# A change to a kernel

A Trainium2 kernel in raw Bass. Each change is traced through the code before it is run; then its result is given, and at the end why.

## The inputs

From the reference program:

~~~python
kernel_name = 'mk_xattn_seq_d1_seqx_r4_6362f5'
~~~

The reference program's inputs, by name, type and shape:

~~~text
x: float32 [16, 112, 320]
ctx_768: float32 [16, 375, 192]
L0_xattn_n1_g: float32 [320]
L0_xattn_n1_b: float32 [320]
L0_xattn_q1: float32 [320, 320]
L0_xattn_k1: float32 [320, 320]
L0_xattn_v1: float32 [320, 320]
L0_xattn_o1_w: float32 [320, 320]
L0_xattn_o1_b: float32 [320]
L0_xattn_n2_g: float32 [320]
L0_xattn_n2_b: float32 [320]
L0_xattn_q2: float32 [320, 320]
L0_xattn_k2: float32 [192, 320]
L0_xattn_v2: float32 [192, 320]
L0_xattn_o2_w: float32 [320, 320]
L0_xattn_o2_b: float32 [320]
L0_xattn_n3_g: float32 [320]
L0_xattn_n3_b: float32 [320]
L0_xattn_ff_w1: float32 [320, 2560]
L0_xattn_ff_b1: float32 [2560]
L0_xattn_ff_w2: float32 [1280, 320]
L0_xattn_ff_b2: float32 [320]
~~~

## The kernel

This version passes the check below. Parts that the changes do not touch are left out, as marked.

~~~python
from contextlib import ExitStack
import concourse.bass as bass
from concourse import mybir
ALU = mybir.AluOpType
ACT = mybir.ActivationFunctionType
AX = mybir.AxisListType
F32 = mybir.dt.float32
F32R = mybir.dt.float32r
BF16 = mybir.dt.bfloat16
B, N, D = 16, 112, 320
H, DH = 20, 16
CTX, J = 192, 375
JP = J + 1
F = 4 * D
PAIRS = B // 2
T = 2 * N
HG = H // 4
JT, JW = 3, J // 3
# ... lines 19 to 24 left out
PASSES_D = [(0, 0, 128), (1, 0, 128), (0, 1, 128), (2, 2, 128), (3, 2, 128), (2, 3, 128),
# ... lines 26 to 29 left out
def r32(ap):
    return ap.bitcast(F32R)
# ... lines 32 to 38 stand in the diff
            k += offset * self.per
        return p * self.per + (k + self.lead)
# ... lines 41 to 46 left out
class Ring:
    def __init__(self, ctx, nc, name, banks, parts):
        self.ready = Signal(ctx, nc, name + "_ready", 0)
        self.used = [Signal(ctx, nc, f"{name}_used{i}", 0) for i in range(len(banks))]
# ... lines 51 to 56 left out
    def number(self, at, name, every=1):
# ... lines 58 to 66 left out
    def wait_free(self, eng, at, name):
        u = self.used[self.slot(at, name)]
        eng.wait_ge(u.sem, self.number(at, name, len(self.banks)) + u.lead)
    def wait_used(self, eng, at, name):
        u = self.used[self.slot(at, name)]
        eng.wait_ge(u.sem, self.number(at, name, len(self.banks)) + (1 + u.lead))
    def wait_ready(self, eng, at, name):
        eng.wait_ge(self.ready.sem, self.number(at, name) + (1 + self.ready.lead))
    def release(self, ins, at, name):
        ins.then_inc(self.used[self.slot(at, name)].sem, 1)
def build(nc, x, ctx_t, q1, k1, v1, o1, q2, k2, v2, o2, w1, w2, ln_cols, b1_cols, bias_rows, ident, out):
    top = ExitStack()
    with top:
# ... lines 80 to 82 left out
        q2_scr = dram("q2_scr", [PAIRS, 3, D, T], BF16)
        k2_scr = dram("k2_scr", [B, 3, D, JP], BF16)
        v2_scr = dram("v2_scr", [B, JW, JT * H * VW], F32)
        x1_scr = dram("x1_scr", [B, N, D], F32)
        def sbt(ctx, name, shape, dt=F32):
            return ctx.enter_context(nc.sbuf_tensor(name, shape, dt))
        ps = top.enter_context(nc.psum_tensor("ps", [128, 8, 512], F32))
# ... lines 90 to 96 left out
        def load_weights(sp, W, chunks, which):
            for i in which:
                kind, sources, w, c0, n = chunks[i]
                raw = W.raw[i]
                if i >= 2:
                    sp.wait_ge(W.lo.sem, i - 1)
                for src, at, m in sources:
                    if kind == "d":
                        views = [(raw[:, 0:2, at:at + m], src[0:256].rearrange("(k p) m -> p k m", p=128)),
                                 (raw[0:64, 2, at:at + m], src[256:320]), (raw[64:128, 2, at:at + m], src[256:320])]
                    elif kind == "c":
                        views = [(raw[:, 0, at:at + m], src[0:128]), (raw[0:64, 1, at:at + m], src[128:192]),
                                 (raw[64:128, 1, at:at + m], src[128:192])]
                    else:
                        flat = raw[:].rearrange("p a b -> p (a b)")[:, 0:n * D].rearrange("p (k m) -> p k m", m=D)
                        views = [(flat, src[c0 * 128:(c0 + n) * 128].rearrange("(k p) m -> p k m", p=128))]
                    for dst, s in views:
                        sp.dma_start(dst, s).then_inc(W.loaded[i].sem, 16)
        def split_hi(eng, copy, W, chunks, which):
            for i in which:
                kind, sources, w, c0, n = chunks[i]
                raw = W.raw[i]
                eng.wait_ge(W.loaded[i].sem, 16 * len(sources) * (1 if kind == "f" else 3))
# ... lines 120 to 126 left out
                ins.then_inc(W.hi.sem, 1)
        def split_lo(eng, W, chunks, which):
            for i in which:
                kind, _, w, c0, n = chunks[i]
                raw = W.raw[i]
                eng.wait_ge(W.hi.sem, i + 1)
# ... lines 133 to 142 left out
                ins.then_inc(W.lo.sem, 1)
        def ln_stats(dve, L, n, p, s, src, batches):
            for b in batches:
                ins = dve.bn_stats(n.stats[:, b, :], src[:, b, :])
            ins.then_inc(n.stats_done.sem, 1)
            dve.wait_ge(n.stats_done.sem, n.stats_done.at(p, s + 1))
            dve.memset(L.tick[:], 0.0)
            for b in batches:
                ins = dve.bn_aggr(n.mv[:, b, :], n.stats[:, b, :])
            ins.then_inc(n.aggr_done.sem, 1)
        def ln_scale(dve, L, n, p, s, src, batches):
            dve.wait_ge(n.rstd_done.sem, n.rstd_done.at(p, s + 1))
            for b in batches:
                ins = dve.tensor_scalar(L.z[:, b, 0:D], src[:, b, :], n.mv[:, b, 0:1], n.rstd[:, b:b + 1],
                                        ALU.subtract, ALU.mult)
            ins.then_inc(n.z_done.sem, 1)
        def ln_rstd(pool, n, p, s, batches):
            c = slice(batches[0], batches[-1] + 1)
            pool.wait_ge(n.aggr_done.sem, n.aggr_done.at(p, s + 1))
            pool.tensor_tensor(n.ve[:, c], n.mv[:, c, 1], epsc[:, c], ALU.add).then_inc(n.var_done.sem, 1)
            pool.wait_ge(n.var_done.sem, n.var_done.at(p, s + 1))
            pool.tensor_tensor(n.rstd[:, c], n.ve[:, c], neghalf[:, c], ALU.pow).then_inc(n.rstd_done.sem, 1)
        def turned(uses):
            return list(zip(uses, [(0, 1), (2,)] if len(uses) == 2 else [(0,), (1,), (2,)]))
        def ln_turn(pe, L, n, p, at, uses):
            pe.wait_ge(n.z_done.sem, n.z_done.at(p, n.z_done.per))
            for use, tiles in turned(uses):
                L.dense.wait_free(pe, at, use)
                for i, kt in enumerate(tiles):
                    for b in range(2):
                        c = i * T + b * N
                        mm = pe.transpose(ps[:, L.dense.bank(at, use), c:c + N], L.z[:, b, 128 * kt:128 * kt + 128], eye[0:N, 0:N])
                mm.then_inc(L.dense.ready.sem, 1)
        def ln_hi(act, L, n, at, uses, hT, which=None):
            for use, tiles in turned(uses) if which is None else [turned(uses)[i] for i in which]:
                L.dense.wait_ready(act, at, use)
                bank = L.dense.bank(at, use)
                for i, kt in enumerate(tiles):
                    if kt < 2:
                        ins = act.activation(r32(hT[:, 2 * kt, :]), ps[:, bank, i * T:i * T + T], ACT.Identity,
                                             scale=lnc[:, n.norm, kt, 0:1], bias=lnc[:, n.norm, kt, 1:2])
                    else:
                        for half in range(2):
                            ins = act.activation(r32(hT[64 * half:64 * half + 64, 4, :]), ps[0:64, bank, 0:T], ACT.Identity,
                                                 scale=lnc[0:64, n.norm, 2, 0:1], bias=lnc[0:64, n.norm, 2, 1:2])
                ins.then_inc(n.h_hi.sem, 1)
        def ln_whole(dve, L, n, p, at, uses):
            for u, (use, tiles) in enumerate(turned(uses)):
                dve.wait_ge(n.h_hi.sem, n.h_hi.at(p, u + 1))
                for i, kt in enumerate(tiles):
                    rows = min(128, D - 128 * kt)
                    ins = dve.tensor_scalar(L.h[0:rows, kt, :], ps[0:rows, L.dense.bank(at, use), i * T:i * T + T],
                                            lnc[0:rows, n.norm, kt, 0:1], lnc[0:rows, n.norm, kt, 1:2], ALU.mult, ALU.add)
                L.dense.release(ins, at, use)
        def ln_lo(pool, L, n, at, uses, hT):
            for use, tiles in turned(uses):
                L.dense.wait_used(pool, at, use)
                for kt in tiles:
                    rows = min(128, D - 128 * kt)
                    ins = pool.tensor_tensor(r32(hT[0:rows, 2 * kt + 1, :]), L.h[0:rows, kt, :], hT[0:rows, 2 * kt, :], ALU.subtract)
            ins.then_inc(n.h_lo.sem, 1)
        def part_first(act, L, p, at, u, use, rows, cols, stored):
            L.dense.wait_ready(act, at, use)
            st = L.stored[u % len(L.stored)]
            act.wait_ge(st.sem, st.at(p, stored))
            act.copy(L.parts[u % len(L.stored)][0:rows, 0, 0:cols], ps[0:rows, L.dense.bank(at, use), 0:cols])\
               .then_inc(L.part0.sem, 1)
        def part_second(act, L, p, at, u, use, rows, cols, stored):
            L.dense.wait_used(act, at, use)
            act.copy(L.parts[u % len(L.stored)][0:rows, 1, 0:cols], L.rest[u % len(L.stored)][0:rows, 0:cols])\
               .then_inc(L.part1.sem, 1)
        def parts_act(act, L, p, at, units):
            for i, unit in enumerate(units):
                part_first(act, L, p, at, *unit)
                if i:
                    part_second(act, L, p, at, *units[i - 1])
            part_second(act, L, p, at, *units[-1])
        def parts_dve(dve, L, p, at, units):
            for u, use, rows, cols, _ in units:
                dve.wait_ge(L.part0.sem, L.part0.at(p, u + 1))
                dve.wait_ge(L.part2.sem, L.part2.at(p, u + 1 - len(L.stored)))
                slot = u % len(L.stored)
                ins = dve.tensor_tensor(L.rest[slot][0:rows, 0:cols], ps[0:rows, L.dense.bank(at, use), 0:cols],
                                        L.parts[slot][0:rows, 0, 0:cols], ALU.subtract)
                L.dense.release(ins, at, use)
        def parts_pool(pool, L, p, units):
            for u, _, rows, cols, _ in units:
                pool.wait_ge(L.part1.sem, L.part1.at(p, u + 1))
                slot = u % len(L.stored)
                pool.tensor_tensor(L.parts[slot][0:rows, 2, 0:cols], L.rest[slot][0:rows, 0:cols],
                                   L.parts[slot][0:rows, 1, 0:cols], ALU.subtract).then_inc(L.part2.sem, 1)
        def store_parts(sp, L, p, u, rows, tiles, cols, dst):
            slot = u % len(L.stored)
            sp.wait_ge(L.part2.sem, L.part2.at(p, u + 1))
            for c in range(3):
                src = L.parts[slot][0:rows, c, 0:tiles * cols]
                if tiles > 1:
                    src = src.rearrange("p (m t) -> p m t", m=tiles)
                    d = dst[c].rearrange("a (m p) t -> p (a m) t", p=128)
                else:
                    d = dst[c].rearrange("a p t -> p (a t)")
                sp.dma_start(d, src).then_inc(L.stored[slot].sem, 16)
# ... lines 245 to 247 left out
        def max_dve(dve, L, p, m, heads, b, h0, width):
# ... lines 249 to 252 left out
            dve.tensor_reduce(L.mx[:, b, h0:h0 + heads], src, AX.X, ALU.max).then_inc(L.max_used.sem, 1)
# ... lines 254 to 260 left out
        def negmax_turn(pe, L, p, b, bank, wait_free, ready):
            pe.wait_ge(L.nm_done.sem, L.nm_done.at(p, b + 1))
            wait_free(pe)
            pe.transpose(ps[:, bank, 0:N], L.nm[:, b, :], eye[0:N, 0:N]).then_inc(ready.sem, 1)
# ... lines 265 to 313 left out
        def tail_divide(dve, L, p, b, at):
            for half, (use, h0, heads) in enumerate([(f"t{b}a", 0, 16), (f"t{b}b", 16, 4)]):
                L.dense.wait_ready(dve, at, use)
                src = ps[0:N, L.dense.bank(at, use), 0:heads * 32].rearrange("p (h c) -> p h c", c=32)
                dve.reciprocal(L.rsum[:, h0:h0 + heads], src[:, :, DH]).then_inc(L.rsum_done.sem, 1)
# ... lines 319 to 358 left out
        def cols_product(pe, L, at, use, xT, w, blocks, passes):
            L.dense.wait_free(pe, at, use)
            width = xT.shape[2]
            for j, (w0, m) in enumerate(blocks):
                for i, (xs, ws, rows) in enumerate(passes):
                    mm = pe.matmul(ps[0:m, L.dense.bank(at, use), j * width:j * width + width], r32(w[0:rows, ws, w0:w0 + m]),
                                   r32(xT[0:rows, xs, :]), start=i == 0, stop=i == len(passes) - 1)
            mm.then_inc(L.dense.ready.sem, 1)
        def common(ctx, tag, dense_parts, parts_per, slots, slot_stores, maxima, banks, tiles, part_cols):
# ... lines 368 to 373 left out
            def norm(number, calls, uses=2):
                n = Norm()
                n.norm = number
                name = f"ln{number}_"
                n.stats_done = sig(name + "stats_done", calls)
                n.aggr_done = sig(name + "aggr_done", calls)
                n.var_done = sig(name + "var_done", calls)
                n.rstd_done = sig(name + "rstd_done", calls)
                n.z_done = sig(name + "z_done", calls)
                n.h_hi = sig(name + "h_hi", uses)
                n.h_lo = sig(name + "h_lo", 1)
                n.stats = sbt(ctx, tag + name + "stats", [N, 2, 6])
                n.mv = sbt(ctx, tag + name + "mv", [N, 2, 2])
                n.ve = sbt(ctx, tag + name + "ve", [N, 2])
                n.rstd = sbt(ctx, tag + name + "rstd", [N, 2])
                return n
            L.sig, L.norm = sig, norm
            L.st_banks, L.max_banks, L.pv_banks, dense_banks = banks
            L.dense = Ring(ctx, nc, tag + "_dense", dense_banks, dense_parts)
            L.signals += [L.dense.ready, *L.dense.used]
            L.part0 = sig("part0", parts_per)
            L.part1 = sig("part1", parts_per)
            L.part2 = sig("part2", parts_per, slots)
            L.stored = [Signal(ctx, nc, f"{tag}_stored{i}", slot_stores) for i in range(slots)]
            L.signals += L.stored
# ... lines 399 to 417 left out
            L.h = sbt(ctx, tag + "_h", [128, KT, T])
            L.hT = sbt(ctx, tag + "_hT", [128, 6, T])
            L.parts = [sbt(ctx, f"{tag}_parts{i}", [128, 3, part_cols], BF16) for i in range(slots)]
            L.rest = [sbt(ctx, f"{tag}_rest{i}", [128, part_cols]) for i in range(slots)]
            L.qs = sbt(ctx, tag + "_qs", [STACK + 2, H, T], BF16)
            L.mx = sbt(ctx, tag + "_mx", [N, 2, H])
            L.nm_hi = sbt(ctx, tag + "_nm_hi", [N, 2, H], BF16)
            L.nm = sbt(ctx, tag + "_nm", [N, 2, 128])
# ... lines 426 to 430 left out
            L.onT = sbt(ctx, tag + "_onT", [128, 6, N])
# ... lines 432 to 438 stand in the diff
        def load_x(sp, L, n, before, src):
            if before is not None:
                sp.wait_ge(n.z_done.sem, n.z_done.at(before, 1))
            sp.dma_start(L.x[:], src.rearrange("b n d -> n b d")).then_inc(L.x_loaded.sem, 16)
# ... lines 443 to 450 left out
        wqo = sbt(top, "wqo", [128, 5, 2 * D])
# ... lines 452 to 454 left out
        with ExitStack() as ctx:
# ... lines 456 to 466 stand in the diff
                return g + (g > TURN)
# ... lines 468 to 474 left out
            chunks = [("d", [(q1, 0, D), (k1, D, D)], wqk, 0, 2 * D),
                      ("d", [(v1, 0, D), (o1, D, D)], wvo, 0, 2 * D),
                      ("c", [(k2, 0, D), (v2, D, D)], wkv, 0, 2 * D),
                      ("d", [(q2, 0, D), (o2, D, D)], wqo, 0, 2 * D)]
            chunks += [("d", [(w1[:, c:c + 2 * D], 0, 2 * D)], wf1, c, 2 * D) for c in range(0, 2 * F, 2 * D)]
            chunks += [("f", [(w2, 0, D)], wf2, 0, 6), ("f", [(w2, 0, D)], wf2, 6, FT - 6)]
            FIRST, REST = range(3), range(3, len(chunks))
            W = Weights()
            W.raw = [(raw_first if i in FIRST else raw_rest)[(i - 3) % 2] for i in range(len(chunks))]
            W.loaded = [Signal(ctx, nc, f"w_loaded{i}", 0, 0) for i in range(len(chunks))]
            W.hi = Signal(ctx, nc, "w_hi", 0, 0)
            W.lo = Signal(ctx, nc, "w_lo", 0, 0)
            ks = sbt(ctx, "a_ks", [STACK + 2, H, T], BF16)
# ... lines 488 to 490 left out
            vc = sbt(ctx, "vc", [JW, 2, JT, H * VW])
            init_done = Signal(ctx, nc, "init_done", 0, 0)
            ks_ones = Signal(ctx, nc, "ks_ones", 0, 0)
# ... lines 494 to 496 left out
            stack_loaded = L.sig("stack_loaded", 16 * 12)
# ... lines 498 to 503 stand in the diff
                @block.sync
                def _(sp):
                    load_x(sp, L, ln1, None, x[0:2])
# ... lines 507 to 511 left out
                    def load_ctx(c):
                        for dst, lo, hi in ((ctxr[:, 0, 0:J], 0, 128), (ctxr[0:64, 1, 0:J], 128, CTX), (ctxr[64:128, 1, 0:J], 128, CTX)):
                            sp.dma_start(dst, c[:, lo:hi].rearrange("a c t -> c (a t)")).then_inc(ctx_loaded.sem, 16)
                    def store_qk(s, row, units):
                        for u, tiles, r0 in [((0, 2, 0), (1, 2, 256), (2, 1, 512))[u] for u in units]:
                            store_parts(sp, L, s, u, 128, tiles, T,
# ... lines 518 to 535 left out
                    def store_values(at, b, row):
                        L.dense.wait_used(sp, at, f"c{b}v2")
                        sp.dma_start(v2_scr[bass.ds(row, 1)].rearrange("a p c -> p (a c)"),
                                     vc[:, b].rearrange("p t c -> p (t c)")).then_inc(vc_stored[b].sem, 16)
# ... lines 540 to 543 left out
                    store_values(("pro", 0), 0, 0)
# ... lines 545 to 547 left out
                    def body(p, at):
                        stage = at[0] != "last"
# ... lines 550 to 552 left out
                        else:
                            load_weights(sp, W, chunks, REST[:1])
                        store_keys(p, 1, range(2, 3), 2 * p + 1)
# ... lines 556 to 561 stand in the diff
                        if stage:
                            sp.wait_ge(ctx_lo.sem, ctx_lo.at((p, 1), 1))
# ... lines 564 to 566 left out
                        if stage:
# ... lines 568 to 570 left out
                            sp.wait_ge(L.st_ready.sem, L.st_ready.at(p, 2 * HG))
                            wait_stored((p, 1), 96)
# ... lines 573 to 579 stand in the diff
                            load_xb(sp, L, x[bass.ds(2 * p + 2, 2)])
                    with sp.Fori(0, PAIRS - 2) as p:
# ... lines 582 to 589 stand in the diff
                        ln_turn(pe, L, ln1, s, at, ("h0", "h1", "h2"))
                    def stage_qk(s, at, i):
                        if i == 0:
                            pe.wait_ge(ln1.h_lo.sem, ln1.h_lo.at(s, 1))
                        blocks = ([(0, 128), (128, 128)], [(256, 128), (384, 128)], [(512, 128)])[i]
                        cols_product(pe, L, at, f"qk{i}", L.hT, wqk, blocks, PASSES_D)
                    def stage_v(at, b):
                        rows_product(pe, L, at, f"v{b}", L.hT, b * N, N, wvo, 0, PASSES_D)
                    def context(p, at, b, i):
                        if i == 0:
                            pe.wait_ge(ctx_lo.sem, ctx_lo.at(p, b + 1))
                        if i < KT:
                            cols_product(pe, L, at, CONTEXT[b][i], ctxT, wkv, [(128 * i, min(128, D - 128 * i))], PASSES_C)
# ... lines 603 to 617 left out
                    stage_norm(0, ("pro", 0))
                    pe.wait_ge(W.lo.sem, 1)
                    for i in range(3):
                        stage_qk(0, ("pro", 0), i)
                    pe.wait_ge(W.lo.sem, 2)
                    for b in range(2):
                        stage_v(("pro", 0), b)
                    pe.wait_ge(W.lo.sem, 3)
                    for i in range(6):
                        context(0, ("pro", 0), 0, i)
                    for i in range(2):
                        context(0, ("pro", 0), 1, i)
                    def body(p, at):
# ... lines 631 to 636 stand in the diff
                        for g in range(2 * HG):
                            group_max(p, g)
# ... lines 639 to 647 left out
                                context((p, 1), at, 0, i)
                        pe.wait_ge(ks_ones.sem, 1)
# ... lines 650 to 655 stand in the diff
                                tail_turn(pe, L, p, 0, at)
                                if stage:
# ... lines 658 to 678 left out
                def _(act):
# ... lines 680 to 682 left out
                    def context_values(p, at, b, tiles):
                        act.wait_ge(vc_stored[b].sem, vc_stored[b].at(p, 0))
                        for jt in tiles:
                            L.dense.wait_ready(act, at, f"c{b}v{jt}")
                            ins = act.copy(vc[:, b, jt].rearrange("p (h c) -> p h c", c=VW)[:, :, 0:DH],
                                           ps[0:JW, L.dense.bank(at, f"c{b}v{jt}"), 0:D].rearrange("p (h d) -> p h d", d=DH))
                            L.dense.release(ins, at, f"c{b}v{jt}")
# ... lines 690 to 696 left out
                    split_hi(act, act.copy, W, chunks, range(1))
                    ln_hi(act, L, ln1, ("pro", 0), ("h0", "h1", "h2"), L.hT)
                    split_hi(act, act.copy, W, chunks, range(1, 3))
                    context_hi(0, 0)
                    parts_act(act, L, 0, ("pro", 0), units_qk)
                    for b in range(2):
                        stage_values(("pro", 0), b)
                    parts_act(act, L, 0, ("pro", 0), units_k2[0])
                    context_values(0, ("pro", 0), 0, range(JT))
                    context_hi(0, 1)
                    parts_act(act, L, 0, ("pro", 0), units_k2[1][:2])
                    def body(p, at):
# ... lines 709 to 714 stand in the diff
                            context_hi((p, 1), 0)
                            parts_act(act, L, (p, 1), at, units_qk)
                        else:
# ... lines 718 to 733 stand in the diff
                            if g == HG + 2:
                                tail_hi(act, L, p, 0, at)
# ... lines 736 to 738 left out
                        if stage:
                            stage_values(at, 1)
                            part_first(act, L, (p, 1), at, *units_k2[1][0])
                        tail_hi(act, L, p, 1, at)
                        if stage:
                            part_second(act, L, (p, 1), at, *units_k2[1][0])
                            parts_act(act, L, (p, 1), at, units_k2[1][1:2])
                    with act.Fori(0, PAIRS - 2) as p:
# ... lines 747 to 750 left out
                def _(dve):
# ... lines 752 to 754 left out
                    dve.wait_ge(L.x_loaded.sem, L.x_loaded.at(0, 16))
                    ln_stats(dve, L, ln1, 0, 0, L.x, range(2))
                    ln_scale(dve, L, ln1, 0, 0, L.x, range(2))
                    split_lo(dve, W, chunks, range(1))
                    ln_whole(dve, L, ln1, 0, ("pro", 0), ("h0", "h1", "h2"))
                    split_lo(dve, W, chunks, range(1, 3))
                    parts_dve(dve, L, 0, ("pro", 0), units_qk)
                    dve.wait_ge(L.x_loaded.sem, L.x_loaded.at(1, 16))
                    ln_stats(dve, L, ln1, 1, 0, L.x, range(2))
                    parts_dve(dve, L, 0, ("pro", 0), units_k2[0])
                    ln_scale(dve, L, ln1, 1, 0, L.x, range(2))
                    parts_dve(dve, L, 0, ("pro", 0), units_k2[1][:2])
                    dve.memset(ks[STACK:STACK + 2], 1.0).then_inc(ks_ones.sem, 1)
                    def body(p, at):
# ... lines 769 to 774 stand in the diff
                            if g % HG == HG - 1:
                                negmax_dve(dve, L, p, g // HG, max_slot(g) + 1)
                            if g == TURN:
                                rows(p, 0)
                            if stage and g in (5, 7):
                                parts_dve(dve, L, (p, 1), at, [units_qk[(g - 5) // 2]])
                        rows(p, 1)
                        if stage:
                            parts_dve(dve, L, (p, 1), at, units_qk[2:])
# ... lines 784 to 796 stand in the diff
                        tail_add(dve, L, p, 0, at)
                        if not stage:
                            split(REST[3:4])
                        tail_divide(dve, L, p, 1, at)
                        if stage:
                            parts_dve(dve, L, (p, 1), at, units_k2[1][:1])
                        tail_lo(dve, L, p, 1, at)
                        if stage:
                            parts_dve(dve, L, (p, 1), at, units_k2[1][1:2])
# ... lines 806 to 819 left out
                def _(pool):
# ... lines 821 to 831 left out
                    ln_rstd(pool, ln1, 0, 0, range(2))
                    ln_lo(pool, L, ln1, ("pro", 0), ("h0", "h1", "h2"), L.hT)
                    context_lo(0, 0)
                    parts_pool(pool, L, 0, units_qk)
                    ln_rstd(pool, ln1, 1, 0, range(2))
                    parts_pool(pool, L, 0, units_k2[0])
                    context_lo(0, 1)
                    parts_pool(pool, L, 0, units_k2[1][:2])
                    def body(p, at):
# ... lines 841 to 855 stand in the diff
                        body(p, ("loop", p))
                    body(PAIRS - 2, ("late", PAIRS - 2))
                    body(PAIRS - 1, ("last", PAIRS - 1))
        with ExitStack() as ctx:
            BODY = ["f0", "f1", "f2", "f3", "nm0", "f4", "f5", "f6", "nm1", "f7", "h0", "h1", "t0a", "t0b", "q0", "t0c", "q1",
# ... lines 861 to 867 stand in the diff
            ln2, ln3 = L.norm(1, 1), L.norm(2, 2)
            BK_ACC = 2
            h3T = sbt(ctx, "h3T", [128, 6, T])
            x3b = sbt(ctx, "x3b", [N, 2, D])
            gl = sbt(ctx, "gl", [128, 2, T])
            uf = sbt(ctx, "uf", [128, 2, T])
            UR = 5
# ... lines 875 to 880 stand in the diff
            v_loaded = [L.sig(f"v_loaded{b}", 16) for b in range(2)]
# ... lines 882 to 888 left out
            units_q = [(0, "q0", 128, 2 * T, 0), (1, "q1", 64, T, 0)]
# ... lines 890 to 899 left out
            with nc.Block() as block:
                @block.sync
                def _(sp):
                    def load_keys(b, row):
                        load_stack(sp, kc[b], K_PARTS, [k2_scr[bass.ds(row, 1), c] for c in range(3)], k_loaded[b].sem)
                    def load_values(b, row):
                        sp.dma_start(vc[b][:].rearrange("p t c -> p (t c)"),
                                     v2_scr[bass.ds(row, 1)].rearrange("a p c -> p (a c)")).then_inc(v_loaded[b].sem, 16)
                    def store_q(s, row):
                        store_parts(sp, L, s, 0, 128, 2, T, [q2_scr[bass.ds(row, 1), c, 0:256] for c in range(3)])
                        store_parts(sp, L, s, 1, 64, 1, T, [q2_scr[bass.ds(row, 1), c, 256:D] for c in range(3)])
                    def load_q(s, row):
                        for st in L.stored:
                            sp.wait_ge(st.sem, st.at(s, 48))
                        load_stack(sp, L.qs, Q_PARTS, [q2_scr[bass.ds(row, 1), c] for c in range(3)], q_loaded.sem)
# ... lines 915 to 927 stand in the diff
                        for b in range(2):
                            negmax_send(sp, L, b, lambda e: L.dense.wait_used(e, at, f"nm{b}"))
                        if stage:
                            sp.wait_ge(L.st_ready.sem, L.st_ready.at(p, HG * JT))
                            load_keys(0, 2 * p + 2)
                            sp.wait_ge(L.pv_done.sem, L.pv_done.at(p, HG))
                            load_values(0, 2 * p + 2)
                            store_q((p, 1), p + 1)
                            sp.wait_ge(L.st_ready.sem, L.st_ready.at(p, 2 * HG * JT))
                            load_q((p, 1), p + 1)
                            load_keys(1, 2 * p + 3)
                            sp.wait_ge(L.pv_done.sem, L.pv_done.at(p, 2 * HG))
                            load_values(1, 2 * p + 3)
                            L.dense.wait_used(sp, at, "o1")
# ... lines 942 to 946 left out
                    sp.wait_ge(out_stored.sem, out_stored.at(PAIRS, 0))
                @block.tensor
                def _(pe):
# ... lines 950 to 968 left out
                    def feed_down(q, t):
# ... lines 970 to 972 left out
                        for b in range(2):
                            for n, (us, ws) in enumerate([(0, 0), (1, 0), (0, 1)]):
# ... lines 975 to 981 left out
                    def stage_norm(s, at):
                        ln_turn(pe, L, ln2, s, at, ("h0", "h1"))
                    def stage_q(s, at, i):
# ... lines 985 to 993 stand in the diff
                        pe.wait_ge(k_loaded[0].sem, k_loaded[0].at(p, 96))
                        for i in range(EARLY + 1):
# ... lines 996 to 998 left out
                            if fed:
                                if i == 0:
                                    pe.wait_ge(ln3.h_lo.sem, ln3.h_lo.at(q, 1))
# ... lines 1002 to 1047 left out
                    pe.wait_ge(ln3.h_lo.sem, ln3.h_lo.at(PAIRS - 1, 1))
# ... lines 1049 to 1053 left out
                def _(act):
                    def gelu(q, at, i):
# ... lines 1056 to 1058 left out
                        act.activation(gl[:, i % 2, :], ps[:, L.dense.bank(at, f"f{i}"), T:2 * T], ACT.Gelu,
# ... lines 1060 to 1063 left out
                        act.copy(r32(uT[:, i % UR, 0, :]), uf[:, i % 2, :]).then_inc(u_hi.sem, 1)
                    def feed(q, at, i):
# ... lines 1066 to 1073 stand in the diff
                            for i in range(EARLY + 2):
                                feed(q, at, i)
                            upper(q, at, EARLY + 1)
                        for g in range(2 * HG):
                            exp_act(act, L, p, g, JT, JW)
# ... lines 1079 to 1082 left out
                            if stage:
                                if g in (3, 4):
                                    ln_hi(act, L, ln2, at, ("h0", "h1"), L.hT, [g - 3])
# ... lines 1086 to 1103 left out
                def _(dve):
# ... lines 1105 to 1109 left out
                    def gate(q, at, i):
                        dve.wait_ge(gelu_done.sem, gelu_done.at(q, i + 1))
                        dve.wait_ge(u_lo.sem, u_lo.at(q, i - 1))
                        ins = dve.scalar_tensor_tensor(out=uf[:, i % 2, :], in0=ps[:, L.dense.bank(at, f"f{i}"), 0:T],
# ... lines 1114 to 1118 left out
                        for b in range(2):
                            dve.tensor_tensor(x3b[:, b], ps[0:N, BK_ACC + b, 0:D], x3b[:, b], ALU.add).then_inc(acc_used.sem, 1)
# ... lines 1121 to 1131 stand in the diff
                            if i == 4:
                                negmax_dve(dve, L, p, 0, H)
# ... lines 1134 to 1143 left out
                        if stage:
                            dve.wait_ge(L.x_loaded.sem, L.x_loaded.at((p, 1), 16))
# ... lines 1146 to 1156 left out
                        L.dense.wait_used(dve, at, "o0")
# ... lines 1158 to 1164 left out
                        L.dense.wait_used(dve, at, "o1")
# ... lines 1166 to 1173 left out
                    for i in range(FT):
                        gate(PAIRS - 1, ("epi", PAIRS), i)
                    add_out(PAIRS - 1)
                @block.gpsimd
                def _(pool):
                    def residual(q, last):
                        pool.wait_ge(out_stored.sem, out_stored.at(last, 16))
                        pool.tensor_tensor(x3b[:], L.xo[:], brow[:, 2:3, :].broadcast_to([N, 2, D]), ALU.add).then_inc(x3b_done.sem, 1)
                    def lower(q, tiles):
                        for i in tiles:
# ... lines 1184 to 1193 stand in the diff
                    def body(p, at, fed, stage):
                        q = before(p)
# ... lines 1196 to 1200 left out
                        if stage:
                            ln_rstd(pool, ln2, (p, 1), 0, range(2))
                            ln_lo(pool, L, ln2, at, ("h0", "h1"), L.hT)
                            parts_pool(pool, L, (p, 1), units_q)
                        ln_rstd(pool, ln3, p, 0, range(1))
# ... lines 1206 to 1239 left out
~~~

## The check

Each version is built for the chip and then run in the instruction-level simulator with its race detector on. The run must end, and the outputs must be finite and agree with the reference within bounds. A version can fail by a data race, a semaphore race, a deadlock, NaN or inf, wrong values, a read of memory that it has not written, or a refusal by the build. The simulator fills memory that was never written with NaN and refuses most reads of bytes that still belong to an earlier tile. The race detector takes semaphore waits and drains, with what follows from them, as order. Queue order serves between TensorE's matmuls and transposes, except in the row-tile case below; on another engine it does not order a compute instruction's write after an earlier compute instruction's read, whatever the distance. It also counts as data races, when nothing orders them, two engines on one PSUM bank and 32-partition quadrant, reads included; two matmuls from different row tiles of one tiling mode into one bank and quadrant; and two Pool instructions in which different Q7 cores both read or both write the same 16 partitions, the cores being counted from each operand's start partition. A wait on an engine's compute instruction covers its earlier compute instructions. Most reads of SBUF or PSUM bytes last written under another tensor's name are refused, padding included.

## Change 1, to the kernel above

~~~diff
--- before.py
+++ after.py
@@ -32,7 +32,7 @@
 class Signal:
     def __init__(self, ctx, nc, name, per, lead=1):
         self.sem = ctx.enter_context(nc.semaphore(name))
-        self.per, self.lead = per, lead
+        self.per, self.lead, self.given = per, lead, 0
     def at(self, p, k):
         if isinstance(p, tuple):
             p, offset = p
@@ -432,7 +432,7 @@
             return L
         def begin(eng, L):
             for s in L.signals:
-                eng.sem_inc(s.sem, s.lead)
+                eng.sem_inc(s.sem, s.lead + s.given)
             eng.memset(ps[:, L.pv_banks[0]:L.pv_banks[-1] + 1, 0:N], 0.0)
             eng.memset(L.z[:], 0.0)
             eng.memset(L.nm[:], 0.0)
@@ -456,11 +456,12 @@
             CONTEXT = [[f"c{b}{kind}{m}" for kind in "kv" for m in range(3)] for b in range(2)]
             BODY = ["h0", "h1", "h2", "c1k2", "c1v0", "c1v1", "c1v2", "qk0", "qk1", "qk2", "c0k0", "c0k1", "c0k2", "c0v0",
                     "c0v1", "c0v2", "t0a", "t0b", "v0", "t0c", "o0", "t1a", "t1b", "v1", "c1k0", "t1c", "c1k1", "o1"]
+            LAST = ["h0", "h1", "h2", "c1k2", "c1v0", "c1v1", "c1v2", "q0", "q1", "t0a", "t0b", "t0c", "o0", "t1a", "t1b", "t1c", "o1"]
             STAGE = ["h0", "h1", "h2", "qk0", "qk1", "qk2", "v0", "v1"] + CONTEXT[0] + CONTEXT[1][0:2]
             L = common(ctx, "a", [("pro", STAGE, 0, 1), ("loop", BODY, 0, PAIRS - 2),
-                                  ("late", BODY, PAIRS - 2, 1), ("last", [n for n in BODY if n not in STAGE], PAIRS - 1, 1)],
+                                  ("late", BODY, PAIRS - 2, 1), ("last", LAST, PAIRS - 1, 1)],
                        9, 3, 16 * 9, 2 * HG + 2, ((0, 1), (2, 3, 0, 1), (2, 3), (4, 5, 6, 7)), 1, 2 * T)
-            ln1 = L.norm(0, 1, 3)
+            ln1, ln2 = L.norm(0, 1, 3), L.norm(1, 1, 3)
             TURN = HG + 1
             turn_slot = (TURN + 1, 2 * HG + 1)
             def max_slot(g):
@@ -498,6 +499,7 @@
             vc_stored = [L.sig(f"vc_stored{b}", 16) for b in range(2)]
             xo_stored = L.sig("xo_stored", 16)
             units_qk = [(u, f"qk{u}", 128, 2 * T if u < 2 else T, 0) for u in range(3)]
+            units_q = [(0, "q0", 128, 2 * T, 0), (1, "q1", 64, T, 0)]
             units_k2 = [[(3 + 3 * b + m, f"c{b}k{m}", min(128, D - 128 * m), JP, 48 * (b + 1)) for m in range(KT)]
                         for b in range(2)]
             with nc.Block() as block:
@@ -556,6 +558,9 @@
                         store_values(at, 1, 2 * p + 1)
                         if at[0] == "loop":
                             load_x(sp, L, ln1, (p, 1), x[bass.ds(2 * p + 4, 2)])
+                        elif at[0] == "late":
+                            sp.wait_ge(xo_stored.sem, xo_stored.at(1, 0))
+                            load_x(sp, L, ln1, (p, 1), x1_scr[0:2])
                         if not stage:
                             load_weights(sp, W, chunks, REST[1:2])
                         send(p, 0)
@@ -573,7 +578,10 @@
                             load_stacks(p + 1)
                             store_keys((p, 1), 1, range(2), 2 * p + 3)
                         else:
-                            load_weights(sp, W, chunks, REST[2:])
+                            load_weights(sp, W, chunks, REST[2:4])
+                            store_parts(sp, L, PAIRS, 0, 128, 2, T, [q2_scr[0:1, c, 0:256] for c in range(3)])
+                            store_parts(sp, L, PAIRS, 1, 64, 1, T, [q2_scr[0:1, c, 256:D] for c in range(3)])
+                            load_weights(sp, W, chunks, REST[4:])
                         L.dense.wait_used(sp, at, "o1")
                         sp.dma_start(x1_scr[bass.ds(2 * p, 2)].rearrange("b n d -> n b d"), L.xo[:]).then_inc(xo_stored.sem, 16)
                         if stage:
@@ -582,8 +590,8 @@
                         body(p, ("loop", p))
                     body(PAIRS - 2, ("late", PAIRS - 2))
                     body(PAIRS - 1, ("last", PAIRS - 1))
-                    for s in [*L.stored, *vc_stored, xo_stored]:
-                        sp.wait_ge(s.sem, s.at(PAIRS, 0))
+                    for i, s in enumerate([*L.stored, *vc_stored, xo_stored]):
+                        sp.wait_ge(s.sem, s.at(PAIRS, 48 if i < 2 else 0))
                 @block.tensor
                 def _(pe):
                     def stage_norm(s, at):
@@ -631,6 +639,8 @@
                         stage = at[0] != "last"
                         if stage:
                             stage_norm((p, 1), at)
+                        else:
+                            ln_turn(pe, L, ln2, 0, at, ("h0", "h1", "h2"))
                         for i in range(2, 6):
                             context(p, at, 1, i)
                         pe.wait_ge(stack_loaded.sem, stack_loaded.at(p, stack_loaded.per))
@@ -650,6 +660,11 @@
                         pe.wait_ge(L.max_used.sem, L.max_used.at(p, L.max_used.per))
                         for g in range(2 * HG):
                             scores_pe(pe, L, p, g, ks, 1, N, (g // HG) * N)
+                            if g in (2, 3) and not stage:
+                                if g == 2:
+                                    pe.wait_ge(ln2.h_lo.sem, ln2.h_lo.at(0, 1))
+                                    pe.wait_ge(W.lo.sem, REST[0] + 1)
+                                cols_product(pe, L, at, f"q{g - 2}", L.hT, wqo, [[(0, 128), (128, 128)], [(256, 64)]][g - 2], PASSES_D)
                             if 2 <= g <= 4 and stage:
                                 context((p, 1), at, 0, g + 1)
                             if g == HG + 1:
@@ -709,6 +724,8 @@
                         stage = at[0] != "last"
                         if stage:
                             ln_hi(act, L, ln1, at, ("h0", "h1", "h2"), L.hT)
+                        else:
+                            ln_hi(act, L, ln2, at, ("h0", "h1", "h2"), L.hT)
                         parts_act(act, L, p, at, units_k2[1][2:])
                         context_values(p, at, 1, range(JT))
                         if stage:
@@ -718,16 +735,18 @@
                             split_hi(act, act.copy, W, chunks, REST[:2])
                         for g in range(2 * HG):
                             exp_act(act, L, p, g, 1, N)
+                            if not stage and g in (3, 4):
+                                part_second(act, L, PAIRS, at, *units_q[g - 3])
+                            if not stage and g in (2, 3):
+                                part_first(act, L, PAIRS, at, *units_q[g - 2])
                             if stage:
                                 if 2 <= g <= 4:
                                     part_second(act, L, (p, 1), at, *units_k2[0][g - 2])
                                 if 1 <= g <= 3:
                                     part_first(act, L, (p, 1), at, *units_k2[0][g - 1])
-                                if g == 4:
-                                    context_values((p, 1), at, 0, range(1))
-                                if g == 5:
-                                    context_values((p, 1), at, 0, range(1, JT))
-                                if g == HG:
+                                if 4 <= g <= 6:
+                                    context_values((p, 1), at, 0, range(g - 4, g - 3))
+                                if g == HG + 3:
                                     context_hi((p, 1), 1)
                                 if g == HG + 1:
                                     stage_values(at, 0)
@@ -769,6 +788,8 @@
                         stage, far = at[0] != "last", at[0] == "loop"
                         if stage:
                             ln_whole(dve, L, ln1, (p, 1), at, ("h0", "h1", "h2"))
+                        else:
+                            ln_whole(dve, L, ln2, 0, at, ("h0", "h1", "h2"))
                         parts_dve(dve, L, p, at, units_k2[1][2:])
                         for g in range(2 * HG):
                             max_dve(dve, L, p, max_slot(g), 4, g // HG, 4 * (g % HG), N)
@@ -784,13 +805,15 @@
                             parts_dve(dve, L, (p, 1), at, units_k2[0])
                         else:
                             split_lo(dve, W, chunks, REST[:2])
-                        if far:
+                            parts_dve(dve, L, PAIRS, at, units_q)
+                        n, s = (ln1, (p, 2)) if far else (ln2, 0)
+                        if stage:
                             dve.wait_ge(L.x_loaded.sem, L.x_loaded.at((p, 2), 16))
-                            ln_stats(dve, L, ln1, (p, 2), 0, L.x, range(2))
+                            ln_stats(dve, L, n, s, 0, L.x, range(2))
                         dve.wait_ge(xo_stored.sem, xo_stored.at(p, 0))
                         tail_divide(dve, L, p, 0, at)
-                        if far:
-                            ln_scale(dve, L, ln1, (p, 2), 0, L.x, range(2))
+                        if stage:
+                            ln_scale(dve, L, n, s, 0, L.x, range(2))
                         if not stage:
                             split(REST[2:3])
                         tail_lo(dve, L, p, 0, at)
@@ -841,15 +864,21 @@
                         stage = at[0] != "last"
                         if stage:
                             ln_lo(pool, L, ln1, at, ("h0", "h1", "h2"), L.hT)
+                        else:
+                            ln_lo(pool, L, ln2, at, ("h0", "h1", "h2"), L.hT)
                         parts_pool(pool, L, p, units_k2[1][2:])
                         if stage:
                             context_lo((p, 1), 0)
                             parts_pool(pool, L, (p, 1), units_qk)
                         bias_add(pool, L, p, 0)
+                        if not stage:
+                            parts_pool(pool, L, PAIRS, units_q)
                         if stage:
                             parts_pool(pool, L, (p, 1), units_k2[0])
                             if at[0] == "loop":
                                 ln_rstd(pool, ln1, (p, 2), 0, range(2))
+                            else:
+                                ln_rstd(pool, ln2, 0, 0, range(2))
                             context_lo((p, 1), 1)
                             parts_pool(pool, L, (p, 1), units_k2[1][:2])
                     with pool.Fori(0, PAIRS - 2) as p:
@@ -861,7 +890,7 @@
                     "o0", "f8", "t1a", "t1b", "t1c", "o1", "f9", "g0", "g1"]
             STAGE = ["h0", "h1", "q0", "q1"]
             FEED = [f"f{i}" for i in range(FT)]
-            L = common(ctx, "c", [("pro", STAGE, 0, 1), ("first", [n for n in BODY if n not in FEED], 0, 1),
+            L = common(ctx, "c", [("first", [n for n in BODY if n not in FEED], 0, 1),
                                   ("loop", BODY, 1, PAIRS - 2), ("last", [n for n in BODY if n not in STAGE], PAIRS - 1, 1),
                                   ("epi", FEED, PAIRS, 1)],
                        2, 2, 48, 2 * H, ((0, 1, 4), (5, 0, 1, 4), (5,), (6, 7)), JT, 2 * T)
@@ -875,6 +904,9 @@
             uT = sbt(ctx, "uT", [128, UR, 2, T])
             kc = [sbt(ctx, f"kc{b}", [STACK + 2, H, JP], BF16) for b in range(2)]
             vc = [sbt(ctx, f"vcc{b}", [JW, JT, H * VW]) for b in range(2)]
+            for s in (ln2.stats_done, ln2.aggr_done, ln2.var_done, ln2.rstd_done, ln2.z_done, ln2.h_hi, ln2.h_lo,
+                      L.x_loaded, L.part0, L.part1, L.part2, *L.stored):
+                s.given = s.per
             ones_done = Signal(ctx, nc, "ones_done", 0, 0)
             x3b_done = L.sig("x3b_done", 1)
             k_loaded = [L.sig(f"k_loaded{b}", 96) for b in range(2)]
@@ -915,13 +947,12 @@
                     def store_out(q, row):
                         sp.wait_ge(acc_used.sem, acc_used.at(q, 2))
                         sp.dma_start(out[bass.ds(row, 2)].rearrange("b n d -> n b d"), x3b[:]).then_inc(out_stored.sem, 16)
-                    load_x(sp, L, ln2, None, x1_scr[0:2])
+                    load_q(0, 0)
+                    load_keys(0, 0)
+                    load_keys(1, 1)
+                    for b in range(2):
+                        load_values(b, b)
                     load_xb(sp, L, x1_scr[0:2])
-                    for b in range(2):
-                        load_keys(b, b)
-                        load_values(b, b)
-                    store_q(0, 0)
-                    load_q(0, 0)
                     def body(p, at, feed, stage):
                         if stage:
                             load_x(sp, L, ln2, p, x1_scr[bass.ds(2 * p + 2, 2)])
@@ -985,9 +1016,6 @@
                         if i == 0:
                             pe.wait_ge(ln2.h_lo.sem, ln2.h_lo.at(s, 1))
                         cols_product(pe, L, at, f"q{i}", L.hT, wqo, [[(0, 128), (128, 128)], [(256, 64)]][i], PASSES_D)
-                    stage_norm(0, ("pro", 0))
-                    for i in range(2):
-                        stage_q(0, ("pro", 0), i)
                     def body(p, at, fed, stage):
                         q = before(p)
                         pe.wait_ge(q_loaded.sem, q_loaded.at(p, 96))
@@ -1066,8 +1094,6 @@
                         gelu(q, at, i)
                         if i:
                             upper(q, at, i - 1)
-                    ln_hi(act, L, ln2, ("pro", 0), ("h0", "h1"), L.hT)
-                    parts_act(act, L, 0, ("pro", 0), units_q)
                     def body(p, at, fed, stage):
                         q = before(p)
                         if fed:
@@ -1121,11 +1147,6 @@
                     def head_max(p, heads):
                         for m in heads:
                             max_dve(dve, L, p, m, 1, m // H, m % H, J)
-                    dve.wait_ge(L.x_loaded.sem, L.x_loaded.at(0, 16))
-                    ln_stats(dve, L, ln2, 0, 0, L.x, range(2))
-                    ln_scale(dve, L, ln2, 0, 0, L.x, range(2))
-                    ln_whole(dve, L, ln2, 0, ("pro", 0), ("h0", "h1"))
-                    parts_dve(dve, L, 0, ("pro", 0), units_q)
                     def body(p, at, fed, stage):
                         q = before(p)
                         for i in range(EARLY + 1):
@@ -1184,10 +1205,6 @@
                             pool.wait_ge(u_hi.sem, u_hi.at(q, i + 1))
                             pool.tensor_tensor(r32(uT[:, i % UR, 1, :]), uf[:, i % 2, :], uT[:, i % UR, 0, :],
                                                ALU.subtract).then_inc(u_lo.sem, 1)
-                    ln_rstd(pool, ln2, 0, 0, range(2))
-                    ln_lo(pool, L, ln2, ("pro", 0), ("h0", "h1"), L.hT)
-                    parts_pool(pool, L, 0, units_q)
-                    pool.wait_ge(L.part2.sem, L.part2.at(0, 2))
                     for b in range(2):
                         pool.memset(kc[b][STACK:STACK + 2], 1.0).then_inc(ones_done.sem, 1)
                         pool.wait_ge(ones_done.sem, b + 1)
~~~

### Trace

1. Hunks in order.
- `Signal` gains `given = 0`; `begin` adds `s.lead + s.given`.
- Block a: new ring part `LAST`, `ln2 = L.norm(1, 1, 3)`, `units_q`.
- a/SP: `x1_scr[0:2]` loaded in "late"; q2 parts of pair 0 stored in "last"; final waits changed.
- a/PE, ACT, DVE, Pool: norm 2 and q0/q1 of pair 0. `context_values` spread over g=4..6; `context_hi((p,1),1)` moved from g=5 to g=8.
- Block c: ring part "pro" removed, `given = per` on ln2's signals, `x_loaded`, `part0..2` and `stored`. The prologue is removed on all five engines, with its waits.

2. Do the ring numbers in a agree? `STAGE` has 16 uses and `BODY` 28, so "last" starts at slot 0 of banks (4,5,6,7). `LAST` in slots: h0 0, h1 1, h2 2, c1k2 3, c1v0 0, c1v1 1, c1v2 2, q0 3, q1 0, t0a 1, t0b 2, t0c 3, o0 0. PE issues the turns, c1k2 to c1v2, q0 at g=2, q1 at g=3, then the tails. q0 needs c1k2, released by `parts_dve(..., units_k2[1][2:])`. q1 needs c1v0, released by ACT. t0c needs q0, released by `parts_dve(..., PAIRS, at, units_q)`. Consistent.

3. Late load. PAIRS=8, so p=6 in "late". `xo_stored.at(1, 0)` = 17 is the whole of pair 0's store plus the lead. `load_x` waits `ln1.z_done.at((6,1),1)` = 9, reached when pair 7 was scaled in the loop's last trip. DVE waits `x_loaded.at((6,2),16)` = 145 = 1 + 9·16. Closed by that wait. Pool's `ln_rstd(pool, ln2, 0, 0, range(2))` feeds `ln_scale`.

4. Buffers in "last". Could `ln_hi(ln2)` overwrite `hT` while v1's matmul reads it? It waits for h0's ready, which PE gives after v1, and PE matmuls complete in order. `L.z` is rewritten in "late" only after `ln_whole` has waited on `h_hi`, behind PE's transposes.

5. Parts. `part2` has per 9 and lead 3. Unit 0 of PAIRS makes DVE wait for 72+1-3+3 = 73, i.e. 70 real completions, unit 6 of pair 7 included (same slot 0). `stored.at(8,0)` = 1153 covers all earlier stores of the slot. SP ends with `at(PAIRS, 48 if i < 2 else 0)`, matching slots 0 and 1. q0 spans 448 columns, inside one 512-column bank and `part_cols` 448.

6. Deadlock in "last"? PE at g=2 waits `W.lo` 4. DVE's `split_lo(REST[:2])` needs `W.hi` 4 and 5 from ACT, before ACT's exp loop. Chunks 3 and 4 need only `W.lo` 2 and 3. SP loads chunks 5 and 6 (W.lo 4 and 5), then waits for part2; ACT gives part1 after exp 3 and exp 4. Chunk 7 needs `W.lo` 6 from `split(REST[2:3])`, whose chunk 5 is already issued. ACT `part_first(q0)` follows exp 2 and PE's q0 follows scores 2. No cycle in the printed lines.

7. Loop reordering. v0, v1, v2 are made by PE at g=2,3,4 and read at g=4,5,6. `context_hi((p,1),1)` at g=8 still follows the ready of c0v2, so `ctxT` is free. t0b, v0 and t0c take the slots of c0v0, c0v1 and c0v2, all released by ACT at g=6 at the latest, before it waits for v0.

8. Block c numbers. `ln2.z_done` starts at 2, so `load_x(..., ln2, 0, ...)` passes and the next load reaches 33 = `x_loaded.at((0,1),16)`. `stored` starts at 49 = `at(0,48)`. `part2` starts at 4 and unit 0 of pair 1 reaches 5. The visible ring has 16 non-feed names and 26 in all, even for two banks, so dropping 4 keeps the slots. `q2_scr` row 0 has landed by a's final SP waits.

9. What did the removed prologue order in c? Old PE began with `ln_turn`, waiting for `z_done` from DVE's `ln_scale`. That increment lay behind DVE's earlier work. The question is what that work was: `begin` does `eng.sem_inc(...)` for all signals first, then `eng.memset(ps[:, L.pv_banks[0]:...], 0.0)`, then memsets `L.z` and `L.nm`. None of these memsets increments anything.

10. Where is `begin` called? Its call is in left-out lines. In a it must follow `vc_stored` and `xo_stored`, since it walks `L.signals`. From `xo_stored` to `with nc.Block()` the code is printed and holds no call, so in a it runs inside the block. It writes PSUM, which GpSimd cannot do; the printed sync program opens with `load_x`. The DVE queue is the natural place, and c is presumably built likewise.

11. Bank trace in c. `pv_banks` is (5,), `max_banks` (5,0,1,4). `begin` memsets bank 5, columns 0:112, all quadrants. New PE `body(0)` starts with `pe.wait_ge(q_loaded.sem, q_loaded.at(p, 96))`, then `k_loaded[0]`. The DMAs on SP supply those increments and `begin`'s lead supplies the rest. `load_q` waits only for `stored` 49, met by `begin`'s sem_inc, which stands before the memset. Free-slot leads for the maxima are likewise given before it. The first maximum goes to bank 5.

12. Does anything else place the memset before that matmul? ACT and Pool prologue chains are gone; Pool's `ones_done` follows only Pool's memsets. DVE's first later increment would be `max_used`, after reading the maximum PE has already written. An early sem_inc says nothing of a later memset, so the DVE write and the PE write of bank 5 stay unordered in the printed lines. In a, PE still goes through `stage_norm(0, ("pro", 0))` and its `z_done` wait, so a is safe.

13. Remaining. The dropped `pool.wait_ge(L.part2.sem, L.part2.at(0, 2))` separated Pool parts work from the `kc` memset; that work is gone as well. `L.z` and `L.nm` memsets precede later DVE increments before PE reads them.

14. Ranking: block a and the preset counts hold. The one fault is c's start, where PE's first maxima in bank 5 have lost the order after `begin`'s memset; long loads in between do not give order to a race detector. The residual doubt is the unseen place of the call. A data race on PSUM bank 5 is forecast.

Verdict before the run: it fails with a data race (chance of passing: 30 in 100).

### Result

The version failed with a data race.

~~~text
PsumBankConflict: PSUM bank conflict (core 0): PE WRITE(ps) and the earlier DVE WRITE(ps) both use PSUM bank 5, partitions 0-31, and nothing orders them: the earlier instruction is DVE instruction #448 and engine PE is only synchronized with DVE instructions through #447.
Prior Instruction I-6495 : DVE Memset out=[dt.float32@ps_set+2560:[[4096, 128], [1, 112]]] mode=Const constant=0 
Current Instruction I-3326 :  PE Matmult wait:S[c_max_used]>=1 out=[dt.float32@ps_set+2560:[[4096, 112], [1, 375]]] in=[dt.bfloat16@kc0_set:[[7520, 96], [1, 375]], dt.bfloat16@c_qs_set:[[4480, 96], [1, 112]]] start_tensor_calc=True stop_tensor_calc=True tile_size=(128, 128) tile_position=(0, 0)  update:S[c_max_ready]++1
~~~

## Trying a fix

Steps 9 to 12 found this fault. DVE #448 is the memset of bank 5 in `begin`; PE, through `c_max_used`>=1, knows DVE only through #447. A repair is an increment on that memset and a PE wait for it, replacing the order from the removed prologue.

~~~diff
--- before.py
+++ after.py
@@ -392,4 +392,5 @@
             L.dense = Ring(ctx, nc, tag + "_dense", dense_banks, dense_parts)
             L.signals += [L.dense.ready, *L.dense.used]
+            L.zeroed = Signal(ctx, nc, tag + "_zeroed", 0, 0)
             L.part0 = sig("part0", parts_per)
             L.part1 = sig("part1", parts_per)
@@ -434,5 +435,5 @@
             for s in L.signals:
                 eng.sem_inc(s.sem, s.lead + s.given)
-            eng.memset(ps[:, L.pv_banks[0]:L.pv_banks[-1] + 1, 0:N], 0.0)
+            eng.memset(ps[:, L.pv_banks[0]:L.pv_banks[-1] + 1, 0:N], 0.0).then_inc(L.zeroed.sem, 1)
             eng.memset(L.z[:], 0.0)
             eng.memset(L.nm[:], 0.0)
@@ -1017,4 +1018,5 @@
                             pe.wait_ge(ln2.h_lo.sem, ln2.h_lo.at(s, 1))
                         cols_product(pe, L, at, f"q{i}", L.hT, wqo, [[(0, 128), (128, 128)], [(256, 64)]][i], PASSES_D)
+                    pe.wait_ge(L.zeroed.sem, 1)
                     def body(p, at, fed, stage):
                         q = before(p)
~~~

The increment is put on the memset itself, and PE waits for it once before its first body in block c, so every matmul into bank 5 follows the memset. The wait depends on no later PE work and can close no cycle. New risks are one more semaphore per block and a second fault behind the first, such as another order that the removed prologue gave in left-out lines. The printed counts hold, so passing is likelier. Chance of passing: 80 in 100.

The patched version passed the check.

The run confirms that the order after the memset in `begin` was the one fault the check still met; the patched version was not run on a chip. The patch cures it and keeps every part of the change. It gives up PE's freedom to start block c's body before the memset of bank 5 is done. Block a raises the same signal without a wait, and needs none, as its `stage_norm` waits for `z_done`.

## Why change 1 failed

The deciding rule, from the check, is that two engines on one PSUM bank and quadrant need an order between them. Before the change, PE opened block c with `ln_turn`, whose `z_done` wait was met by DVE's `ln_scale`, behind the memset. The Trainium skill's PSUM page makes a simultaneous access a `PSUM_COLLISION`. Whether the two would overlap on a chip, with DMA loads in between, is not run.

The trace in hindsight. The forecast was right. Steps 9 to 12 decided it, and they hold. Recounted and correct: ring parts 16 and 28; waits 9, 17, 145, 73 and 1153; block c's 2, 33, 49 and 5, with 26 names of which 16 are not feeds.

Step 10 rested on the left-out call of `begin`; the message settles it for block c by naming a DVE memset. Step 12 rested partly on left-out DVE lines, and the message confirms it. The patched version keeps the presets, the late load and the reordered block a, so the doubts closed in steps 2 to 8 are borne out in the simulator.

To carry over. When a prologue is removed and its semaphore counts are preset, list the unsignalled writes, such as start-up memsets, that its waits also ordered. An increment issued before a write does not order that write.
